# A change to a kernel

A Trainium2 kernel in raw Bass. Each change is traced through the code before it is run; then its result is given, and at the end why.

## The inputs

From the reference program:

~~~python
kernel_name = 'mk_xattn_ffn_d2_seqx_r8_87b434'
~~~

The reference program's inputs, by name, type and shape:

~~~text
x: float32 [32, 64, 512]
ctx_4096: float32 [32, 64, 512]
L0_xattn_Wq: float32 [512, 4096]
L0_xattn_bq: float32 [4096]
L0_xattn_Wkv: float32 [512, 2048]
L0_xattn_bkv: float32 [2048]
L0_xattn_Wo: float32 [4096, 512]
L0_xattn_bo: float32 [512]
L0_ffn_gate_w: float32 [512, 8]
L0_ffn_up_w: float32 [512, 1024]
L0_ffn_down_w: float32 [1024, 512]
L0_ffn_fc1_w: float32 [512, 256]
L0_ffn_fc2_w: float32 [256, 512]
L0_ffn_expert_w: float32 [256, 256]
L0_ffn_ln_gamma: float32 [512]
L0_ffn_ln_beta: float32 [512]
L1_xattn_wq: float32 [512, 512]
L1_xattn_wk: float32 [128, 512]
L1_xattn_wv: float32 [128, 512]
L1_xattn_wo: float32 [512, 512]
L1_xattn_ln_w: float32 [512]
L1_ffn_W_gate: float32 [512, 8]
L1_ffn_b_gate: float32 [8]
L1_ffn_W_e: float32 [8, 512, 512]
L1_ffn_b_e: float32 [8, 512]
~~~

## The kernel

This version passes the check below. Parts that the changes do not touch are left out, as marked.

~~~python
from collections import namedtuple
from contextlib import ExitStack
import concourse.bass as bass
from concourse import mybir
F32 = mybir.dt.float32
F16 = mybir.dt.float16
U32 = mybir.dt.uint32
ACT = mybir.ActivationFunctionType
ALU = mybir.AluOpType
AX = mybir.AxisListType
ds = bass.ds
P = 128
D = 512
KC = D // P
NTOK = 32 * 64
NT = NTOK // P
NC = 4
CH = NTOK // NC
TC = CH // P
BC = CH // 64
NG = 8
HG = 4
# ... lines 23 to 25 left out
NE = 8
EPS = 1e-5
WS = 64.0
# ... lines 29 to 35 left out
PASSES = ((0, 0), (0, 1), (1, 0))
# ... lines 37 to 43 left out
def build(nc, x, ctxT, wB, wX, biasB, bo, gam, bet, lnw, be, bg, w_split, out):
    with ExitStack() as stack:
        def sb(name, cols, dt=F16):
            return stack.enter_context(nc.sbuf_tensor(name, [P, cols], dt))[:, :]
        def sem(name):
            return stack.enter_context(nc.semaphore(name))
        banks = [stack.enter_context(nc.psum_tensor(f"bank{i}", [P, 512], F32))[:, :] for i in range(8)]
        banks16 = [b.bitcast(F16) for b in banks]
        X = sb("X", NT * D, F32).rearrange("p (t d) -> p t d", t=NT)
        CT = sb("CT", NC * 2 * KC * CH).rearrange("p (c s k n) -> p c s k n", c=NC, s=2, k=KC)
        R1 = sb("R1", 16384)
        R2 = sb("R2", 21504)
# ... lines 56 to 66 left out
        ystat = sb("ystat", 16, F32)
# ... lines 68 to 79 left out
        raw = R3.rearrange("p (s n) -> p s n", s=2)
# ... lines 81 to 85 left out
        XT = R1.rearrange("p (c s k n) -> p c s k n", c=NC, s=2, k=KC)
        GW = 10240
        WBq = [parts(R2, GW * i, KC, CH) for i in range(2)]
        WBkv = [parts(R2, GW * i + 4096, KC, 256) for i in range(2)]
        WBo = [parts(R2, GW * i + 6144, HG, D) for i in range(2)]
# ... lines 91 to 93 left out
        raw_o0 = R2[:, GW + 6144:GW + 10240].bitcast(F32)
# ... lines 95 to 106 left out
        T1 = parts(R4, 2048, KC, CH)
# ... lines 108 to 111 left out
        gamb, betb = R5[:, 0:D], R5[:, D:2 * D]
# ... lines 113 to 156 left out
        def early(n):
# ... lines 158 to 172 left out
        raw_in = [sem("raw_in0"), sem("raw_in1")]
        x_in = [sem(f"x_in{c}") for c in range(NC)]
        const_in, out_done = sem("const_in"), sem("out_done")
        be_in = {e: sem(f"be_in{e}") for e in range(0, NE, 2)}
        w_scaled, w_hi, w_lo = sem("w_scaled"), sem("w_hi"), sem("w_lo")
        w0_hi, w0_lo = sem("w0_hi"), sem("w0_lo")
        kv0_in, q0_in, o0_in, ctx0_in, bias_in = (sem(n) for n in ("kv0_in", "q0_in", "o0_in", "ctx0_in", "bias_in"))
        ctx_hi, ctx_lo = sem("ctx_hi"), sem("ctx_lo")
        id_zero, id_ready, bias_ready, bo_added = sem("id_zero"), sem("id_ready"), sem("bias_ready"), sem("bo_added")
        n_bn, n_mv, n_arg, n_ln, n_r0, n_a, n_a2, n_b, n_r = (sem("n_" + s) for s in "bn mv arg ln r0 a a2 b r".split())
        fx_in = [sem(f"fx_in{t}") for t in range(TC)]
        n_xn, n_hi, n_lo, n_turned, n_stored = (sem("n_" + s) for s in "xn hi lo turned stored".split())
        p_mm, p_hi, p_lo = sem("p_mm"), sem("p_hi"), sem("p_lo")
        s_mm, s_max, s_sub, s_exp, s_sum, s_rec, s_prob, s_phi, s_plo = (
            sem("s_" + s) for s in "mm max sub exp sum rec prob phi plo".split())
        t_in = [sem("t_in0"), sem("t_in1")]
        o_mm, o_hi, o_lo = sem("o_mm"), sem("o_hi"), sem("o_lo")
# ... lines 190 to 196 stand in the diff
        q_in, k_in, pr_in = [sem("q_in0"), sem("q_in1")], sem("k_in"), sem("pr_in")
        a_tq, a_tqev, a_tk, a_tkev = (sem("a_" + s) for s in "tq tqev tk tkev".split())
        b_s, b_max, b_sub, b_exp, b_sum, b_rec, b_phi, b_plo = (
            sem("b_" + s) for s in "s max sub exp sum rec phi plo".split())
        b_t, b_tev, b_o, b_on, b_ohi, b_olo = (sem("b_" + s) for s in "t tev o on ohi olo".split())
        a_to, a_toev, a_y, a_add = (sem("a_" + s) for s in "to toev y add".split())
        r_mm, r_lg, r_top, r_idx, r_f, r_m1, r_m2, r_mask = (sem("r_" + s) for s in "mm lg top idx f m1 m2 mask".split())
        e_mm, e_bias, e_rel, e_acc, x_done = (sem(s) for s in "e_mm e_bias e_rel e_acc x_done".split())
        z_ready = sem("z_ready")
        st_out = sem("st_out")
        z0_ready = sem("z0_ready")
        up_in, fc1_in, ex_in, dn_in, fc2_in = (sem(n) for n in ("up_in", "fc1_in", "ex_in", "dn_in", "fc2_in"))
        wq_in, wo_in = sem("wq_in"), sem("wo_in")
        we_in = [sem(f"we_in{e}") for e in range(NE)]
        waits_passed = sem("waits_passed")
        def alone(eng, sem_, value):
            eng.wait_ge(sem_, value)
            eng.sem_inc(waits_passed, 1)
# ... lines 215 to 223 left out
        def chunk_first(c):
            return c * TC + NT + TC + (1 if c == 2 else 0)
# ... lines 226 to 236 left out
        def _(sp):
            def x_chunk(c):
                sp.dma_start(X[:, c * TC:(c + 1) * TC, :],
                             x[c * CH:(c + 1) * CH, :].rearrange("(t p) d -> p t d", p=P)).then_inc(x_in[c], 16)
            def piece(k, src, conv_before):
                w(sp, w_lo, conv_before)
                n = src.shape[1]
                sp.dma_start(raw[:, kp(k), 0:n], src).then_inc(raw_in[kp(k)], 16)
# ... lines 245 to 248 left out
            sp.dma_start(raw[:, 1, :], ctxT[0]).then_inc(ctx0_in, 16)
# ... lines 250 to 253 left out
            sp.dma_start(raw[:, 0, :], ctxT[1]).then_inc(raw_in[0], 16)
            sp.dma_start(raw_o0, wB[0, :, 3072:5120]).then_inc(o0_in, 16)
            sp.dma_start(bob, bo.broadcast_to([P, D])).then_inc(const_in, 16)
            sp.dma_start(lnwT, lnw).then_inc(const_in, 16)
# ... lines 258 to 263 stand in the diff
            sp.wait_ge(ctx_lo, 2)
# ... lines 265 to 270 stand in the diff
            def spare(k, x, conv_before):
                piece(k, wX[ds(x, 1)].rearrange("a p n -> (a p) n") if not isinstance(x, int) else wX[x], conv_before)
            def store(x, conv):
                sp.wait_ge(w_lo, conv + 1)
                dst = w_split[ds(x, 1)].rearrange("a p n -> (a p) n") if not isinstance(x, int) else w_split[x]
# ... lines 276 to 296 left out
            sp.dma_start(gamb, gam.broadcast_to([P, D])).then_inc(const_in, 16)
            sp.dma_start(betb, bet.broadcast_to([P, D])).then_inc(const_in, 16)
# ... lines 299 to 306 left out
            sp.wait_ge(y_mm, 7 * 16)
# ... lines 308 to 312 left out
            sp.wait_ge(y_mm, 8 * 16)
# ... lines 314 to 404 left out
        def _(pool):
# ... lines 406 to 412 left out
            def split(conv, src, hi, lo, scale=WS, row_scale=None):
                if row_scale is None:
                    g.tensor_scalar(src, src, scale, 1.0, ALU.mult, ALU.mult).then_inc(w_scaled, 1)
                else:
                    for k in range(KC):
                        last = g.tensor_scalar(src[:, k * D:(k + 1) * D], src[:, k * D:(k + 1) * D],
                                               row_scale[:, k:k + 1], scale, ALU.mult, ALU.mult)
                    last.then_inc(w_scaled, 1)
                alone(pool, w_scaled, conv + 1)
                g.tensor_scalar(hi, src, 1.0, 1.0, ALU.mult, ALU.mult).then_inc(w_hi, 1)
                pool.wait_ge(w_hi, conv + 1)
                rest(src, hi, lo)
            def rest(src, hi, lo):
# ... lines 426 to 428 left out
                last.then_inc(w_lo, 1)
            def halves(region, off, total, start=0, n=None):
                n = total if n is None else n
                return region[:, off + start:off + start + n], region[:, off + total + start:off + total + start + n]
            FINE = 512
            def group_piece(k, slot, arrivals, par, j, src=None):
                alone(pool, raw_in[slot], arrivals * 16)
                off, n = ((0, 2048), (4096, 1024), (6144, 2048))[j]
                hi, lo = halves(R2, GW * par + off, n)
                split(k, raw[:, slot, 0:n] if src is None else src, hi, lo)
            def add_bo(c):
                pool.wait_ge(y_add, (c + 1) * TC)
                for t in range(c * TC, (c + 1) * TC):
                    g.tensor_tensor(X[:, t, :], X[:, t, :], bob, ALU.add).then_inc(bo_added, 1)
# ... lines 443 to 455 stand in the diff
                if row_scale is None:
                    g.tensor_scalar(src, src, WS, 1.0, ALU.mult, ALU.mult).then_inc(w_scaled, 1)
                else:
                    for k in range(KC):
                        last = g.tensor_scalar(src[:, k * D:(k + 1) * D], src[:, k * D:(k + 1) * D],
                                               row_scale[:, k:k + 1], WS, ALU.mult, ALU.mult)
                    last.then_inc(w_scaled, 1)
                if stored is not None:
                    alone(pool, st_out, stored * 16)
                alone(pool, w_scaled, conv + 1)
# ... lines 466 to 472 stand in the diff
            pool.wait_ge(const_in, 48)
            for c in range(NC):
                add_bo(c)
            pool.wait_ge(n_lo, NT)
            spare_piece(EX0, EX0 % 2, EX0 // 2 - 1, None, row_scale=lnwT)
            with pool.Fori(0, 3) as i:
                for par in range(2):
                    pool.wait_ge(y_mm, i * 32 + 16 * (par + 1))
# ... lines 481 to 484 left out
                            group_piece(conv, slot, arrivals, par, j)
                        else:
                            spare_piece(conv, slot, arrivals, i * 4 + (2 * par + j - 2))
# ... lines 488 to 499 stand in the diff
            g.memset(REST.ks[:, :, :, 3, :], 0.0).then_inc(z_ready, 1)
            g.memset(REST.qs[:, :, 3, :], 0.0).then_inc(z_ready, 1)
            pool.wait_ge(z_ready, 3)
# ... lines 503 to 507 left out
            def add_experts(n):
                for e in range(1, NE):
# ... lines 510 to 512 left out
                    g.tensor_tensor(acc, acc, tmp[:, e % 2, :], ALU.add).then_inc(e_acc, 1)
                pool.wait_ge(e_acc, n * (NE - 1) + NE - 1)
                xt = X[:, ds(n, 1), :].rearrange("p a d -> p (a d)")
                g.tensor_tensor(xt, xt, acc, ALU.add).then_inc(x_done, 1)
# ... lines 517 to 519 left out
        def newton(dve, s, k, n, sem_r0, sem_a, sem_a2, sem_b, sem_r):
            v_, r0, a_, b_, r_ = (s[:, m * k:(m + 1) * k] for m in (0, 2, 3, 4, 5))
            dve.wait_ge(sem_r0, n + 1)
            if k == 1:
                dve.sem_inc(sem_a, 1)
                nc.vector.tensor_scalar(b_, v_, r0, r0, ALU.mult, ALU.mult).then_inc(sem_a2, 1)
            else:
                nc.vector.tensor_tensor(a_, v_, r0, ALU.mult).then_inc(sem_a, 1)
                dve.wait_ge(sem_a, n + 1)
                nc.vector.tensor_tensor(b_, a_, r0, ALU.mult).then_inc(sem_a2, 1)
            dve.wait_ge(sem_a2, n + 1)
            nc.vector.tensor_scalar(a_, b_, -0.5, 1.5, ALU.mult, ALU.add).then_inc(sem_b, 1)
            dve.wait_ge(sem_b, n + 1)
            if k == 1:
                nc.vector.tensor_scalar(r_, r0, a_, None, ALU.mult).then_inc(sem_r, 1)
            else:
                nc.vector.tensor_tensor(r_, r0, a_, ALU.mult).then_inc(sem_r, 1)
# ... lines 537 to 542 left out
        cbn = cstat[:, 0:24].rearrange("p (t k) -> p t k", t=TC)
        cmv = cstat[:, 24:32].rearrange("p (t k) -> p t k", t=TC)
        croot = cstat[:, 32:56]
        def chunk_stats(dve, c, tile):
            for t in range(TC):
                nc.vector.bn_stats(cbn[:, t, :], tile(t)).then_inc(n_bn, 1)
            chunk_var(dve, c)
        def chunk_var(dve, c, first=None):
            first = c * TC if first is None else first
            for t in range(TC):
                alone(dve, n_bn, first + (t + 1))
                nc.vector.bn_aggr(cmv[:, t, :], cbn[:, t, :]).then_inc(n_mv, 1)
            dve.wait_ge(n_mv, first + TC)
            nc.vector.tensor_scalar(croot[:, 0:TC], cmv[:, :, 1], EPS, None, ALU.add).then_inc(n_arg, 1)
        def chunk_root(act, c):
            root(act, croot, TC, c, n_arg, n_ln, n_r0)
        def chunk_newton(dve, c):
            newton(dve, croot, TC, c, n_r0, n_a, n_a2, n_b, n_r)
# ... lines 561 to 573 left out
        def tile_turn(pe, n, par, bank, stored):
            pe.wait_ge(n_lo, n + 1)
            w(pe, n_stored, stored)
            for sk in range(2 * KC):
                last = pe.transpose(banks16[bank][:, sk * P:(sk + 1) * P],
                                    xs[:, par, sk // KC, (sk % KC) * P:(sk % KC + 1) * P], ident)
            last.then_inc(n_turned, 1)
        def tile_store(act, n, bank, dst):
            act.wait_ge(n_turned, n + 1)
            nc.scalar.activation(dst, banks16[bank][:, 0:2 * KC * P].rearrange("p (a n) -> p a n", a=2 * KC),
                                 ACT.Copy).then_inc(n_stored, 1)
# ... lines 585 to 602 left out
        def x_tile(n):
            return X[:, n, :] if isinstance(n, int) else X[:, ds(n, 1), :].rearrange("p a d -> p (a d)")
        @block.tensor
        def _(pe):
            pe.wait_ge(id_ready, 1)
            def group3(dst, pairs, incs, needs={}):
                m = len(pairs) * len(PASSES)
                k = 0
                for a, b in pairs:
                    if k // len(PASSES) in needs:
                        pe.wait_ge(*needs[k // len(PASSES)])
# ... lines 614 to 619 left out
            def b_proj(s, c, par, j, place=None):
                n = s * 6 + (j if place is None else place)
                w(pe, p_lo, n - 1)
                if isinstance(s, int) and 0 < s < NC and j == 4:
                    pe.wait_ge(ctx_lo, s + 1)
# ... lines 625 to 630 left out
                else:
# ... lines 632 to 635 left out
                    last.then_inc(p_mm, 1)
# ... lines 637 to 643 left out
            def b_pv(s, jb):
                pe.wait_ge(t_in[jb // 2], (s + 1) * 16)
                if jb == 0:
                    pe.wait_ge(p_lo, s * 6 + 6)
                if jb >= 2:
                    pe.wait_ge(o_lo, s * 4 + jb - 1)
                elif not (isinstance(s, int) and s == 0):
# ... lines 651 to 655 left out
                        last = pe.matmul(out_v[:, :, bb, :], V[:, b, p, :],
                                         PTb[:, b * 256:(b + 1) * 256], start=(p == 0), stop=(p == 1))
                last.then_inc(o_mm, 1)
# ... lines 659 to 665 stand in the diff
                                           lambda p, h=h: WBo[par][:, p, h, :]) for h in range(HG)], y_mm)
            def bank_read(c, q):
                kind, m = JOBS[q]
# ... lines 669 to 672 left out
            def ffn_job(c, q):
# ... lines 674 to 678 left out
                wt, src, n = {UP: (Wup, T1, KC), FC1: (Wfc1, T1, KC), EX: (Wex, xlT, 2)}[kind]
                if q == 5:
                    for t in range(TC):
                        mm = group3(banks[5][:, t * NE:(t + 1) * NE],
                                    [(lambda p, k=k: T1[:, p, k, t * P:(t + 1) * P],
                                      lambda p, k=k: Wg0[:, p, k, :]) for k in range(KC)], None)
                    mm.then_inc(g_mm, 1)
                    pe.wait_ge(u_lo, c * 12 + 4)
                group3(banks[q % 2], [(lambda p, k=k: wt[:, p, k, m * P:(m + 1) * P], lambda p, k=k: src[:, p, k, :])
                                      for k in range(n)], u_mm)
# ... lines 689 to 698 stand in the diff
                        b_out(s - 1, par if c > 0 else 1 - par, t)
                if last:
                    for t in range(TC):
# ... lines 702 to 714 left out
                    pe.wait_ge(n_stored, norm + TC)
                    return
                def proj(j):
                    b_proj(s + 1, (c + 1) % NC, par if c < NC - 1 else 1 - par, j)
                if split is not None:
                    pe.wait_ge(w_lo, split)
# ... lines 721 to 730 left out
                proj(4)
                b_pv(s, 2)
                b_pv(s, 3)
                proj(5)
                if early:
                    for t in range(TC):
                        b_out(s, par, t)
                        if t % 2 == 0:
                            turn(t)
# ... lines 740 to 760 stand in the diff
                for k in range(8):
                    split = i * 10 + (conv_of_group(2 + k // NC, 2) + 1) if k % NC == NC - 1 else None
                    b_step(i * 8 + (NC + k), k % NC, 1 - k // NC, False, None, split)
            for s in range(28, 32):
                b_step(s, s % NC, 1, s == 31, NT if s == 31 else None)
            def ffn_down(c, t):
                if t >= 2:
                    pe.wait_ge(f_y, c * TC + t - 1)
                tt = slice(t * P, (t + 1) * P)
                if t == 0 and isinstance(c, int):
# ... lines 771 to 780 left out
            def ffn_chunk(c):
                ahead = c == 2
                for q in range(12):
# ... lines 784 to 786 left out
                    if ahead and q == 9:
                        pe.wait_ge(wq_in, 32)
                        pe.wait_ge(wo_in, 16)
                        pe.wait_ge(f_y, c * TC)
                        project(0, ctx_tile(0), T20)
                for t in range(TC):
# ... lines 793 to 796 left out
                    if ahead and t == 2:
                        pe.wait_ge(z0_ready, 3)
# ... lines 799 to 804 left out
            def project(n, ctx_t, tt):
                pl = home(n)
                if n < 3:
                    pe.wait_ge(n_stored, attn_turn(n) + 1)
# ... lines 809 to 1003 left out
                expert(n, e, T2[n % 2])
        @block.scalar
        def _(act):
# ... lines 1007 to 1013 stand in the diff
            w0_part(WBkv[0][:, 0].rearrange("p k n -> p (k n)"), raw_kv0)
# ... lines 1015 to 1020 stand in the diff
                alone(act, p_mm, s * 6 + (j if place is None else place) + 1)
                if j < 4:
                    sc.activation(qT[:, 0, :, j, :], banks[j % 2].rearrange("p (b l) -> p b l", l=64), ACT.Identity, bias=bias_col(g * HG, j)).then_inc(p_hi, 1)
                elif j == 4:
                    sc.activation(kT[:, 0, :], banks[0], ACT.Identity, bias=bias_col(g, 32)).then_inc(p_hi, 1)
                else:
                    v = banks[1].rearrange("p (t d) -> p t d", t=TC)
                    for odd in range(2):
                        for half in range(2):
                            last = sc.activation(V[64 * half:64 * half + 64, odd:BC:2, 0, :],
                                                 v[64 * odd:64 * odd + 64], ACT.Copy, scale=UN)
                    last.then_inc(p_hi, 1)
# ... lines 1033 to 1036 left out
            def b_step(s, g, gn, last, norm=None):
                def proj(j):
                    if not last:
                        proj_hi(s + 1, gn, j)
                def hi(t):
                    if norm is not None:
                        tile_hi(act, norm + t, t % 2, xnB[:, t % 2, :])
                def turned_x(t):
# ... lines 1045 to 1051 stand in the diff
                    sc.activation(e, e, ACT.Exp, scale=SC0).then_inc(s_exp, 1)
                def phi(hf):
                    act.wait_ge(s_prob, s * 2 + hf + 1)
                    w(act, t_in[hf], s * 16)
                    sc.activation(PPb[:, 8 * hf:8 * hf + 8, 0, :], Eb[:, 8 * hf:8 * hf + 8, :], ACT.Copy).then_inc(s_phi, 1)
# ... lines 1057 to 1061 left out
                if last:
# ... lines 1063 to 1077 left out
                    hi(2)
                    hi(3)
                    turned_x(2)
                    turned_x(3)
                    return
                early = isinstance(s, int) and s < NC - 1
# ... lines 1084 to 1114 stand in the diff
                turned_x(1)
                hi(3)
                turned_x(2)
                turned_x(3)
            def q0_half(h):
                cols = slice(256 * h, 256 * h + 256)
                w0_part(WBq[0][:, 0, :, cols], raw_q0.rearrange("p (k n) -> p k n", k=KC)[:, :, cols])
# ... lines 1122 to 1126 left out
            proj_hi(0, 0, 4, 0)
            x_turned(0, 0)
            tile_hi(act, 2, 0, xnB[:, 0, :])
            x_turned(1, 1)
            tile_hi(act, 3, 1, xnB[:, 1, :])
            q0_half(1)
# ... lines 1133 to 1151 stand in the diff
                b_step(s, 0, (s + 1) // NC, False, (s + 2) * TC if s < 2 else None)
            for i in range(3):
                for k in range(8):
# ... lines 1155 to 1157 left out
            act.wait_ge(y_mm, NG * NC * TC)
            def y_root(n):
                root(act, ystat[:, 8:14], 1, n, y_arg, y_ln, y_r0)
            def job(c, q):
                kind, m = JOBS[q]
                act.wait_ge(u_mm, c * 12 + q + 1)
                if kind == UP:
                    sc.activation(rel[:, m % 2, :], banks[q % 2], ACT.Relu, scale=UN).then_inc(u_rel, 1)
                    act.wait_ge(u_sq, c * 8 + m + 1)
                    sc.activation(hT[:, 0, m, :], h32, ACT.Copy).then_inc(u_hi, 1)
                else:
                    dst = (xlT if kind == FC1 else eoT)[:, 0, m, :]
                    sc.activation(dst, banks[q % 2], ACT.Copy, scale=UN).then_inc(u_hi, 1)
            def ffn_chunk(c):
# ... lines 1172 to 1188 left out
                def hi(t):
                    w(act, fx_in[t], c * 16)
                    tile_hi(act, n + t, t, rel[:, t % 2, :], (attn_turn(0) + 1 if ahead else attn_turn(0)) if t == 0 else 0)
# ... lines 1192 to 1296 left out
            def attn_step(n):
                more, norm = n < NT - 1, n < NT - 2
# ... lines 1299 to 1319 left out
            def ffn_last(c):
# ... lines 1321 to 1325 left out
                act.wait_ge(w_lo, LAST_CONV)
# ... lines 1327 to 1364 left out
        def _(dve):
# ... lines 1366 to 1368 left out
            def lo_of(n, t):
                tile_lo(dve, n, t % 2, xnB[:, t % 2, :])
            def w0_rest(n, dst, src, hi):
# ... lines 1372 to 1380 stand in the diff
                        WBq[0][:, 0, :, cols])
            dve.wait_ge(x_in[0], 16)
            chunk_stats(dve, 0, x_tile)
            chunk_newton(dve, 0)
            xn_of(0, 0, x_tile(0))
            xn_of(1, 1, x_tile(1))
            lo_of(0, 0)
            lo_of(1, 1)
            xn_of(2, 2, x_tile(2))
# ... lines 1390 to 1395 left out
            def lo(dst, src, bias, hi, done):
                v.scalar_tensor_tensor(out=dst, in0=src, scalar=bias, in1=hi, op0=ALU.add, op1=ALU.subtract).then_inc(done, 1)
            def proj_lo(s, g, j, place=None):
                dve.wait_ge(p_hi, s * 6 + (j if place is None else place) + 1)
                if j < 4:
                    lo(qT[:, 1, :, j, :], banks[j % 2].rearrange("p (b l) -> p b l", l=64), bias_col(g * HG, j), qT[:, 0, :, j, :], p_lo)
                elif j == 4:
                    lo(kT[:, 1, :], banks[0], bias_col(g, 32), kT[:, 0, :], p_lo)
                else:
                    vv = banks[1].rearrange("p (t d) -> p t d", t=TC)
                    for odd in range(2):
                        h = slice(64 * odd, 64 * odd + 64)
                        last = v.scalar_tensor_tensor(out=V[0:64, odd:BC:2, 1, :], in0=vv[h], scalar=UN,
                                                      in1=V[h, odd:BC:2, 0, :], op0=ALU.mult, op1=ALU.subtract)
                    last.then_inc(p_lo, 1)
            def b_step(s, c, g, gn, last, norm=None, first_again=False):
                first = None if norm is None else norm % NT
                def stats():
                    if isinstance(s, int) and s == NG * NC - 2:
                        chunk_stats(dve, NC, x_tile)
                    elif norm is not None:
# ... lines 1417 to 1422 stand in the diff
                def xlo(t):
                    if norm is not None:
                        lo_of(norm + t, t)
                def proj(j):
                    if not last:
                        proj_lo(s + 1, gn, j)
                def blocks(hf):
                    return slice(8 * hf, 8 * hf + 8)
                def wide(cols):
                    return cols.unsqueeze(2).to_broadcast([P, 8, 64])
                def shift(hf):
# ... lines 1434 to 1436 left out
                    v.tensor_reduce(smx[:, blocks(hf)], S, AX.X, ALU.max).then_inc(s_max, 1)
                    dve.wait_ge(s_max, n)
                    v.tensor_tensor(Eb[:, blocks(hf), :], S, wide(smx[:, blocks(hf)]), ALU.subtract).then_inc(s_sub, 1)
                def prob(hf):
                    n = s * 2 + hf + 1
                    sums, recs = smx[:, 16 + 8 * hf:24 + 8 * hf], smx[:, 32 + 8 * hf:40 + 8 * hf]
                    dve.wait_ge(s_exp, n)
                    v.tensor_reduce(sums, Eb[:, blocks(hf), :], AX.X, ALU.add).then_inc(s_sum, 1)
                    dve.wait_ge(s_sum, n)
                    v.reciprocal(recs, sums).then_inc(s_rec, 1)
                    dve.wait_ge(s_rec, n)
                    v.scalar_tensor_tensor(out=Eb[:, blocks(hf), :], in0=Eb[:, blocks(hf), :], scalar=PS,
                                           in1=wide(recs), op0=ALU.mult, op1=ALU.mult).then_inc(s_prob, 1)
                def plo(hf):
                    dve.wait_ge(s_phi, s * 2 + hf + 1)
                    v.tensor_tensor(PPb[:, blocks(hf), 1, :], Eb[:, blocks(hf), :], PPb[:, blocks(hf), 0, :],
                                    ALU.subtract).then_inc(s_plo, 1)
                def olo(jb):
                    dve.wait_ge(o_hi, s * 4 + jb + 1)
                    cols = slice(jb * P, (jb + 1) * P)
                    lo(oT[:, 1, :, cols], banks[6 + jb % 2].rearrange("p (h n) -> p h n", h=HG), bias_col(g, 40),
                       oT[:, 0, :, cols], o_lo)
                def add(s, c, t):
                    dve.wait_ge(y_mm, s * 4 + t + 1)
# ... lines 1461 to 1463 left out
                    v.scalar_tensor_tensor(out=xt, in0=banks[6 + t % 2], scalar=UN2, in1=xt,
                                           op0=ALU.mult, op1=ALU.add).then_inc(y_add, 1)
                if last:
# ... lines 1467 to 1490 left out
                    xlo(3)
                    for t in range(1, TC):
                        add(s, c, t)
                    return
                early = isinstance(s, int) and s < 2
                def add_last(t):
                    if not (isinstance(s, int) and s <= 2):
                        add(s - 1, (c - 1) % NC, t)
                shift(0)
# ... lines 1500 to 1542 stand in the diff
                    xlo(2)
                    add(s, c, 1)
                    xnorm(3)
                    xlo(3)
                    add(s, c, 2)
                    add(s, c, 3)
            dve.wait_ge(bias_ready, 1)
# ... lines 1550 to 1571 stand in the diff
                for k in range(8):
                    b_step(i * 8 + (NC + k), k % NC, i * 2 + (1 + k // NC), i * 2 + (1 + (k + 1) // NC), False,
                           first_again=k == 0)
# ... lines 1575 to 1577 left out
            dve.wait_ge(const_in, 80)
            def y_tile(n):
                return y_last if isinstance(n, int) and n == NT - 1 else yn
            def y_stats(n):
                dve.wait_ge(f_y, n + 1)
                v.bn_stats(ystat[:, 0:6], y_tile(n)).then_inc(y_bn, 1)
                alone(dve, y_bn, n + 1)
                v.bn_aggr(ystat[:, 6:8], ystat[:, 0:6]).then_inc(y_mv, 1)
                dve.wait_ge(y_mv, n + 1)
                v.tensor_scalar(ystat[:, 8:9], ystat[:, 7:8], EPS, None, ALU.add).then_inc(y_arg, 1)
# ... lines 1588 to 1602 stand in the diff
                    w(dve, f_y, c * TC)
                if kind == UP:
                    dve.wait_ge(u_rel, c * 8 + m + 1)
                    w(dve, u_lo, c * 12 + q)
                    v.tensor_tensor(h32, rel[:, m % 2, :], rel[:, m % 2, :], ALU.mult).then_inc(u_sq, 1)
                    dve.wait_ge(u_hi, c * 12 + q + 1)
                    v.tensor_tensor(hT[:, 1, m, :], h32, hT[:, 0, m, :], ALU.subtract).then_inc(u_lo, 1)
                else:
                    dst = xlT if kind == FC1 else eoT
                    dve.wait_ge(u_hi, c * 12 + q + 1)
                    v.scalar_tensor_tensor(out=dst[:, 1, m, :], in0=banks[q % 2], scalar=UN,
                                           in1=dst[:, 0, m, :], op0=ALU.mult, op1=ALU.subtract).then_inc(u_lo, 1)
            def gate_sums(c):
                alone(dve, g_mm, c + 1)
                for t in range(TC):
                    mm = v.max(m8[:, t * NE:(t + 1) * NE], banks[5][:, t * NE:(t + 1) * NE])
                mm.then_inc(g_top, 1)
                dve.wait_ge(g_top, c + 1)
                for t in range(TC):
                    mm = v.tensor_scalar(rsum[:, t:t + 1], m8[:, t * NE:t * NE + 1],
                                         m8[:, t * NE + 1:t * NE + 2], UN2, ALU.add, ALU.mult)
                mm.then_inc(g_sum, 1)
            def y_of(c, t):
# ... lines 1626 to 1629 left out
                dve.wait_ge(f_mm, n * 2 + 2)
                part = y_last if n == NT - 1 else h32
                v.tensor_scalar(part, banks[bf], rsum[:, t:t + 1], None, ALU.mult).then_inc(f_rt, 1)
                dve.wait_ge(f_rt, n + 1)
                v.scalar_tensor_tensor(out=y_tile(n), in0=banks[bd], scalar=UN, in1=part, op0=ALU.mult, op1=ALU.add).then_inc(f_y, 1)
            def ffn_chunk(c):
                ahead = c == 2
                for q in range(12):
# ... lines 1638 to 1648 left out
                    if 7 <= q < 11:
                        v.bn_stats(cbn[:, q - 7, :], x_tile(c * TC + TC + (q - 7))).then_inc(n_bn, 1)
# ... lines 1651 to 1656 left out
                def xnorm(t):
                    chunk_xn(dve, m + t, t, x_tile(c * TC + TC + t), rel)
                def xlo(t):
                    tile_lo(dve, m + t, t, rel[:, t % 2, :], 0)
# ... lines 1661 to 1806 left out
            def attn_step(n, odd):
                more, norm = has(n, -1), has(n, -2)
# ... lines 1809 to 1950 left out
~~~

## The check

Each version is built for the chip and then run in the instruction-level simulator with its race detector on. The run must end, and the outputs must be finite and agree with the reference within bounds. A version can fail by a data race, a semaphore race, a deadlock, NaN or inf, wrong values, a read of memory that it has not written, or a refusal by the build. The simulator fills memory that was never written with NaN and refuses most reads of bytes that still belong to an earlier tile.

## Change 1, to the kernel above

~~~diff
--- before.py
+++ after.py
@@ -190,7 +190,7 @@
         y_mm, y_add = sem("y_mm"), sem("y_add")
         u_mm, u_rel, u_sq, u_hi, u_lo = (sem("u_" + s) for s in "mm rel sq hi lo".split())
         g_mm, g_top, g_sum = sem("g_mm"), sem("g_top"), sem("g_sum")
-        f_mm, f_rt, f_y, f_t, f_g, f_b, f_add = (sem("f_" + s) for s in "mm rt y t g b add".split())
+        f_mm, f_rt, f_y, f_g, f_b, f_add = (sem("f_" + s) for s in "mm rt y g b add".split())
         y_bn, y_mv, y_arg, y_ln, y_r0, y_a, y_a2, y_b, y_r = (sem("y_" + s) for s in "bn mv arg ln r0 a a2 b r".split())
         a_q, a_qhi, a_qlo, a_kv, a_kvhi, a_klo, a_kdup = (sem("a_" + s) for s in "q qhi qlo kv kvhi klo kdup".split())
         fn_in, an_in = sem("fn_in"), sem("an_in")
@@ -258,6 +258,7 @@
             sp.dma_start(bgb, bg.broadcast_to([P, NE])).then_inc(const_in, 16)
             for c in range(2, NC):
                 x_chunk(c)
+            sp.wait_ge(raw_in[0], 16)
             sp.dma_start(raw_kv1, wB[1, :, 2048:3072]).then_inc(raw_in[0], 16)
             sp.wait_ge(ctx_lo, 1)
             sp.dma_start(raw[:, 1, :], ctxT[2]).then_inc(raw_in[1], 16)
@@ -265,6 +266,7 @@
             sp.wait_ge(ctx_hi, 2)
             sp.dma_start(raw[:, 0, :], ctxT[3]).then_inc(raw_in[0], 16)
             sp.wait_ge(ctx_lo, 3)
+            sp.wait_ge(p_lo, 15)
             sp.dma_start(raw[:, 1, :], wB[1, :, 0:2048]).then_inc(raw_in[1], 16)
             piece(9, wB[1, :, 3072:5120], 9)
             sp.wait_ge(ctx_lo, NC)
@@ -443,13 +445,25 @@
             pool.wait_ge(id_ready, 2)
             g.memset(V[64:P, :, 1, :], 0.0).then_inc(z_ready, 1)
             pool.wait_ge(z_ready, 1)
+            def ctx_rest(c):
+                pool.wait_ge(ctx_hi, c + 1)
+                CH_, CL_ = (CT[:, c, p].rearrange("p k n -> p (k n)") for p in range(2))
+                for a in range(0, KC * CH, FINE):
+                    q = slice(a, a + FINE)
+                    last = g.tensor_tensor(CL_[:, q], raw[:, (c + 1) % 2, q], CH_[:, q], ALU.subtract)
+                last.then_inc(ctx_lo, 1)
+            ctx_rest(0)
             pool.wait_ge(bias_in, 16)
             g.tensor_scalar(biases, biases, WS, 1.0, ALU.mult, ALU.mult).then_inc(bias_ready, 1)
             pool.wait_ge(bias_ready, 1)
             pool.wait_ge(w0_lo, 3)
             pool.wait_ge(ctx_lo, 1)
             for counted in (w_scaled, w_hi, w_lo):
-                pool.sem_inc(counted, 7)
+                pool.sem_inc(counted, 6)
+            ctx_rest(1)
+            pool.wait_ge(ctx_lo, 2)
+            pool.wait_ge(o0_in, 16)
+            split(6, raw_o0, *halves(R2, 6144, 2048))
             def spare_piece(conv, slot, arrivals, stored, row_scale=None):
                 alone(pool, raw_in[slot], arrivals * 16)
                 src, hi, lo = raw[:, slot, :], staged[:, 0:2048], staged[:, 2048:4096]
@@ -466,7 +480,7 @@
                 g.tensor_scalar(hi, src, 1.0, 1.0, ALU.mult, ALU.mult).then_inc(w_hi, 1)
                 pool.wait_ge(w_hi, conv + 1)
                 rest(src, hi, lo)
-            pool.wait_ge(p_lo, 6)
+            pool.wait_ge(y_mm, 2)
             group_piece(7, 0, 2, 1, 1, raw_kv1)
             group_piece(8, 1, 2, 1, 0)
             group_piece(9, 1, 3, 1, 2)
@@ -488,12 +502,26 @@
             for m in range(3):
                 conv = EXL + m
                 spare_piece(conv, conv % 2, conv // 2 - 1, NX - 3 + m)
+            def add_beta(c):
+                for t in range(TC):
+                    pool.wait_ge(n_xn, (NT if c == 0 else chunk_first(c - 1)) + t + 1)
+                    x = X[:, c * TC + t, :]
+                    if c > 0 or t > 0:
+                        pool.wait_ge(f_b, c * TC + t)
+                    g.tensor_tensor(x, x, betb, ALU.add).then_inc(f_b, 1)
             pool.wait_ge(y_mm, 8 * 16)
             g.memset(TILE0.ks[:, :, :, 3, :], 0.0).then_inc(z0_ready, 1)
             g.memset(TILE0.qs[:, :, 3, :], 0.0).then_inc(z0_ready, 1)
+            pool.wait_ge(z0_ready, 2)
+            pool.wait_ge(const_in, 80)
+            for c in range(NC - 1):
+                add_beta(c)
+            pool.wait_ge(f_b, TC * (NC - 1))
             pool.wait_ge(n_lo, attn_stat(0) + 1)
-            pool.wait_ge(z0_ready, 2)
             g.memset(TILE0.V[64:P, :, 1, :], 0.0).then_inc(z0_ready, 1)
+            pool.wait_ge(z0_ready, 3)
+            add_beta(NC - 1)
+            pool.wait_ge(f_b, NT)
             pool.wait_ge(u_mm, 12 * NC)
             pool.wait_ge(g_mm, NC)
             pool.wait_ge(u_sq, 8 * NC)
@@ -659,7 +687,7 @@
             def b_out(s, par, t):
                 pe.wait_ge(o_lo, s * 4 + (3 if t == 0 else 4))
                 if isinstance(s, int) and s == 0 and t == 0:
-                    pe.wait_ge(w0_lo, 4)
+                    pe.wait_ge(w_lo, 7)
                 if t >= 2:
                     pe.wait_ge(y_add, s * 4 + t - 1)
                 group3(banks[6 + t % 2], [(lambda p, h=h: oT[:, p, h, t * P:(t + 1) * P],
@@ -689,10 +717,14 @@
             def b_step(s, c, par, last, norm=None, split=None):
                 def turn(t):
                     if norm is not None:
-                        tile_turn(pe, norm + t, t % 2, 2 + t % 2, norm + t - 1)
+                        tile_turn(pe, norm + t, t % 2, 4 + t % 2, norm + t - 1)
                 pe.wait_ge(p_lo, 6 if isinstance(s, int) and s == 0 else s * 6 + 5)
                 b_scores(s, 0)
                 b_scores(s, 1)
+                if isinstance(s, int) and s == 0:
+                    for t in (2, 3):
+                        tile_turn(pe, TC + t, t % 2, 4 + t % 2, TC + t - 1)
+                    pe.wait_ge(n_stored, 2 * TC)
                 early = isinstance(s, int) and s < 2
                 def out(t):
                     if not (isinstance(s, int) and s <= 2):
@@ -740,21 +772,29 @@
                             turn(t + 1)
                     pe.wait_ge(n_stored, norm + TC)
             pe.wait_ge(w0_lo, 1)
-            pe.wait_ge(ctx_lo, 1)
+            pe.wait_ge(ctx_hi, 1)
             pe.wait_ge(z_ready, 1)
+            turns = [(sa, sb_) for half in range(2) for sa, sb_ in PASSES if sb_ == half]
+            for m, (sa, sb_) in enumerate(turns):
+                if sb_ == 1:
+                    pe.wait_ge(ctx_lo, 1)
+                for k in range(KC):
+                    last = pe.matmul(banks[0], WBkv[0][:, sa, k, 0:P], CT[:, 0, sb_, k, :], start=(m == 0 and k == 0),
+                                     stop=(m == len(turns) - 1 and k == KC - 1))
+            last.then_inc(p_mm, 1)
             for place, j in enumerate(FIRST):
+                if place == 0:
+                    continue
                 if place == 2:
                     for t in range(TC):
-                        tile_turn(pe, t, t % 2, 2 + t % 2, t - 1)
+                        tile_turn(pe, t, t % 2, 4 + t % 2, t - 1)
                     pe.wait_ge(n_stored, TC)
                     pe.wait_ge(w0_lo, 2)
                 if place == 4:
                     pe.wait_ge(w0_lo, 3)
                 b_proj(0, 0, 0, j, place)
-                if place >= 4:
-                    for t in (0, 1) if place == 4 else (2, 3):
-                        tile_turn(pe, TC + t, t % 2, 2 + t % 2, TC + t - 1)
-            pe.wait_ge(n_stored, 2 * TC)
+            for t in (0, 1):
+                tile_turn(pe, TC + t, t % 2, 4 + t % 2, TC + t - 1)
             for s in range(NC):
                 b_step(s, s, 0, False, (s + 2) * TC if s < 2 else None, conv_of_group(1, 2) + 1 if s == NC - 1 else None)
             for i in range(3):
@@ -1007,7 +1047,7 @@
             sc = nc.scalar
             act.preload_act_table_set("natural_log_exp_and_others")
             def x_turned(n, t):
-                tile_store(act, n, 2 + t % 2, XT[:, n // TC, :, :, t * P:(t + 1) * P].rearrange("p s k n -> p (s k) n"))
+                tile_store(act, n, 4 + t % 2, XT[:, n // TC, :, :, t * P:(t + 1) * P].rearrange("p s k n -> p (s k) n"))
             def w0_part(dst, src):
                 sc.activation(dst, src, ACT.Copy, scale=WS).then_inc(w0_hi, 1)
             act.wait_ge(kv0_in, 16)
@@ -1015,6 +1055,9 @@
             act.wait_ge(ctx0_in, 16)
             sc.activation(CT[:, 0, 0].rearrange("p k n -> p (k n)"), raw[:, 1, :], ACT.Copy).then_inc(ctx_hi, 1)
             chunk_root(act, 0)
+            def ctx_part(c):
+                act.wait_ge(raw_in[(c - 1) % 2], (16, 16, 48)[c - 1])
+                sc.activation(CT[:, c, 0].rearrange("p k n -> p (k n)"), raw[:, (c - 1) % 2, :], ACT.Copy).then_inc(ctx_hi, 1)
             def bias_col(g, a):
                 return biases[:, ds(g + a, 1)] if not isinstance(g, int) else biases[:, g + a:g + a + 1]
             def proj_hi(s, g, j, place=None):
@@ -1045,7 +1088,7 @@
                     if norm is not None and norm < NT:
                         x_turned(norm + t, t)
                     elif norm is not None:
-                        tile_store(act, norm + t, 2 + t % 2, T1[:, :, :, t * P:(t + 1) * P].rearrange("p s k n -> p (s k) n"))
+                        tile_store(act, norm + t, 4 + t % 2, T1[:, :, :, t * P:(t + 1) * P].rearrange("p s k n -> p (s k) n"))
                 def exp(hf):
                     act.wait_ge(s_sub, s * 2 + hf + 1)
                     e = Eb[:, 8 * hf:8 * hf + 8, :]
@@ -1084,31 +1127,32 @@
                 exp(0)
                 exp(1)
                 if early:
+                    phi(0)
                     proj(0)
-                phi(0)
-                phi(1)
-                if early:
+                    phi(1)
                     proj(1)
-                    act.wait_ge(raw_in[s % 2], (32, 16, 48)[s])
-                    sc.activation(CT[:, s + 1, 0].rearrange("p k n -> p (k n)"), raw[:, s % 2, :], ACT.Copy).then_inc(ctx_hi, 1)
                     turn(0)
                     turn(1)
                 else:
+                    phi(0)
+                    phi(1)
                     proj(0)
                     turn(0)
                     turn(1)
                     proj(1)
                 proj(2)
-                if norm is not None:
-                    chunk_root(act, norm // TC)
                 proj(3)
                 o_part(s, g, 0)
                 o_part(s, g, 1)
-                hi(0)
+                if norm is not None:
+                    chunk_root(act, norm // TC)
                 proj(4)
-                hi(1)
                 o_part(s, g, 2)
                 o_part(s, g, 3)
+                hi(0)
+                hi(1)
+                if norm is not None:
+                    ctx_part(s + 2)
                 proj(5)
                 turned_x(0)
                 hi(2)
@@ -1133,19 +1177,18 @@
             x_turned(2, 2)
             x_turned(3, 3)
             proj_hi(0, 0, 5, 1)
+            proj_hi(0, 0, 0, 2)
+            ctx_part(1)
+            proj_hi(0, 0, 1, 3)
             chunk_root(act, 1)
-            proj_hi(0, 0, 0, 2)
-            act.wait_ge(o0_in, 16)
-            w0_part(WBo[0][:, 0].rearrange("p k n -> p (k n)"), raw_o0)
             tile_hi(act, 4, 0, xnB[:, 0, :])
             tile_hi(act, 5, 1, xnB[:, 1, :])
-            proj_hi(0, 0, 1, 3)
+            proj_hi(0, 0, 2, 4)
+            proj_hi(0, 0, 3, 5)
             x_turned(4, 0)
             tile_hi(act, 6, 0, xnB[:, 0, :])
             x_turned(5, 1)
             tile_hi(act, 7, 1, xnB[:, 1, :])
-            proj_hi(0, 0, 2, 4)
-            proj_hi(0, 0, 3, 5)
             x_turned(6, 2)
             x_turned(7, 3)
             for s in range(NC):
@@ -1372,9 +1415,6 @@
                 dve.wait_ge(w0_hi, n)
                 v.scalar_tensor_tensor(out=dst, in0=src, scalar=WS, in1=hi, op0=ALU.mult, op1=ALU.subtract).then_inc(w0_lo, 1)
             w0_rest(1, WBkv[0][:, 1].rearrange("p k n -> p (k n)"), raw_kv0, WBkv[0][:, 0].rearrange("p k n -> p (k n)"))
-            dve.wait_ge(ctx_hi, 1)
-            v.tensor_tensor(CT[:, 0, 1].rearrange("p k n -> p (k n)"), raw[:, 1, :],
-                            CT[:, 0, 0].rearrange("p k n -> p (k n)"), ALU.subtract).then_inc(ctx_lo, 1)
             def q0_rest(h):
                 cols = slice(256 * h, 256 * h + 256)
                 w0_rest(2 + h, WBq[0][:, 1, :, cols], raw_q0.rearrange("p (k n) -> p k n", k=KC)[:, :, cols],
@@ -1417,6 +1457,8 @@
                         if norm < NT:
                             dve.wait_ge(x_in[norm // TC], 16)
                         chunk_stats(dve, norm // TC, lambda t: x_tile(first + t))
+                def bn(t):
+                    v.bn_stats(cbn[:, t, :], x_tile(first + t)).then_inc(n_bn, 1)
                 def xnorm(t):
                     if norm is not None:
                         xn_of(norm + t, t, x_tile(first + t))
@@ -1500,43 +1542,57 @@
                 shift(1)
                 prob(0)
                 if isinstance(s, int) and s < NC - 1:
+                    prob(1)
                     proj(0)
+                    plo(0)
+                    plo(1)
+                    proj(1)
+                    if early:
+                        dve.wait_ge(x_in[norm // TC], 16)
+                        bn(0)
+                        bn(1)
+                    proj(2)
+                    if early:
+                        bn(2)
+                        bn(3)
+                    proj(3)
+                    olo(0)
+                    olo(1)
+                    if early:
+                        chunk_var(dve, norm // TC)
+                    proj(4)
+                    if early:
+                        chunk_newton(dve, norm // TC)
+                    olo(2)
+                    olo(3)
+                    xnorm(0)
+                    xnorm(1)
+                    xlo(0)
+                    xlo(1)
+                    if early:
+                        dve.wait_ge(ctx_hi, s + 3)
+                        v.tensor_tensor(CT[:, s + 2, 1].rearrange("p k n -> p (k n)"), raw[:, (s + 1) % 2, :],
+                                        CT[:, s + 2, 0].rearrange("p k n -> p (k n)"), ALU.subtract).then_inc(ctx_lo, 1)
+                    proj(5)
                 else:
                     add_last(0)
-                prob(1)
-                add_last(1)
-                plo(0)
-                plo(1)
-                if not (isinstance(s, int) and s < NC - 1):
+                    prob(1)
+                    add_last(1)
+                    plo(0)
+                    plo(1)
                     proj(0)
-                add_last(2)
-                add_last(3)
-                if isinstance(s, int) and s < NC - 1:
+                    add_last(2)
+                    add_last(3)
+                    stats()
                     proj(1)
-                    dve.wait_ge(ctx_hi, s + 2)
-                    v.tensor_tensor(CT[:, s + 1, 1].rearrange("p k n -> p (k n)"), raw[:, s % 2, :],
-                                    CT[:, s + 1, 0].rearrange("p k n -> p (k n)"), ALU.subtract).then_inc(ctx_lo, 1)
-                if isinstance(s, int) and s < 2:
                     proj(2)
-                    stats()
-                else:
-                    stats()
-                    if not (isinstance(s, int) and s < NC - 1):
-                        proj(1)
-                    proj(2)
-                proj(3)
-                if norm is not None:
-                    chunk_newton(dve, norm // TC)
-                xnorm(0)
-                xnorm(1)
-                olo(0)
-                olo(1)
-                proj(4)
-                xlo(0)
-                xlo(1)
-                olo(2)
-                olo(3)
-                proj(5)
+                    proj(3)
+                    olo(0)
+                    olo(1)
+                    proj(4)
+                    olo(2)
+                    olo(3)
+                    proj(5)
                 if early:
                     xnorm(2)
                     add(s, c, 0)
@@ -1550,22 +1606,21 @@
             proj_lo(0, 0, 4, 0)
             q0_rest(1)
             proj_lo(0, 0, 5, 1)
+            proj_lo(0, 0, 0, 2)
             dve.wait_ge(x_in[1], 16)
             chunk_stats(dve, 1, lambda t: x_tile(TC + t))
-            proj_lo(0, 0, 0, 2)
+            proj_lo(0, 0, 1, 3)
             chunk_newton(dve, 1)
             xn_of(4, 0, x_tile(4))
             xn_of(5, 1, x_tile(5))
-            proj_lo(0, 0, 1, 3)
             lo_of(4, 0)
             lo_of(5, 1)
+            proj_lo(0, 0, 2, 4)
+            proj_lo(0, 0, 3, 5)
             xn_of(6, 2, x_tile(6))
             xn_of(7, 3, x_tile(7))
-            proj_lo(0, 0, 2, 4)
             lo_of(6, 2)
             lo_of(7, 3)
-            proj_lo(0, 0, 3, 5)
-            w0_rest(4, WBo[0][:, 1].rearrange("p k n -> p (k n)"), raw_o0, WBo[0][:, 0].rearrange("p k n -> p (k n)"))
             for s in range(NC):
                 b_step(s, s, 0, (s + 1) // NC, False, (s + 2) * TC if s < 2 else None)
             with dve.Fori(0, 3) as i:
@@ -1588,15 +1643,13 @@
             def y_norm(n):
                 newton(dve, ystat[:, 8:14], 1, n, y_r0, y_a, y_a2, y_b, y_r)
                 y = y_tile(n)
-                v.tensor_scalar(y, y, ystat[:, 6:7], ystat[:, 13:14], ALU.subtract, ALU.mult).then_inc(f_t, 1)
-                dve.wait_ge(f_t, n + 1)
-                v.tensor_tensor(y, y, gamb, ALU.mult).then_inc(f_g, 1)
+                v.scalar_tensor_tensor(out=y, in0=y, scalar=ystat[:, 6:7], in1=gamb, op0=ALU.subtract, op1=ALU.mult).then_inc(f_g, 1)
             def y_add_to_x(n):
                 y = y_tile(n)
                 dve.wait_ge(f_g, n + 1)
-                v.tensor_tensor(y, y, betb, ALU.add).then_inc(f_b, 1)
                 dve.wait_ge(f_b, n + 1)
-                v.tensor_tensor(x_tile(n), x_tile(n), y, ALU.add).then_inc(f_add, 1)
+                v.scalar_tensor_tensor(out=x_tile(n), in0=y, scalar=ystat[:, 13:14], in1=x_tile(n),
+                                       op0=ALU.mult, op1=ALU.add).then_inc(f_add, 1)
             def job(c, q):
                 kind, m = JOBS[q]
                 if q == 0:
~~~

### Trace

**Step 1. Hunks in order.**
- `f_t` is dropped.
- SP: a `raw_in[0]>=16` wait goes before `raw_kv1`, and a `p_lo>=15` wait goes before `wB[1, :, 0:2048]`.
- Pool: `ctx_rest(0)` and `ctx_rest(1)` write CT lows; the counts are seeded with 6; `split(6)` handles `raw_o0`; `p_lo>=6` becomes `y_mm>=2`.
- Pool: `add_beta` adds `betb` to X and increments `f_b`; the `z0_ready` waits move.
- PE: `b_out` waits `w_lo>=7`; turns use banks 4/5; tiles 6 and 7 turn inside step 0; the first K projection is written out.
- ACT: stores read banks 4/5; `ctx_part(c)` is new; phi, proj, root and hi are reordered; the `WBo` part is gone.
- DVE: the `ctx_lo` 1 write and `w0_rest(4)` are removed; `bn` is new; `b_step` is reordered; the y normalisation is fused.

**Step 2. Producers of `ctx_lo`.** Pool gives 1 and 2. DVE gives 3 in step 0 and 4 in step 1, after `ctx_hi` s+3. Could DVE increment before pool's second? DVE's `proj(4)` of step 0 needs `p_hi`, hence the PE product guarded by `pe.wait_ge(ctx_lo, s + 1)`, which is 2 for s=1. The pool increment therefore comes first.

**Step 3. Raw slot contents.** `ctxT[0]` is in slot 1, read by ACT and by `ctx_rest(0)`, index (0+1)%2=1. `ctxT[2]` overwrites slot 1 after `ctx_lo>=1`, and pool's read has ended by then; ACT's read precedes `ctx_hi` 1, which pool waited on. `ctxT[1]` is in slot 0; `ctxT[3]` follows `ctx_lo>=2` and `ctx_hi>=2`. `wB[1]` into slot 1 follows `ctx_lo>=3`. The bytes are ordered.

**Step 4. Values of `raw_in[1]`.** `ctxT[2]` brings 16, waited on by `ctx_part(2)`. `wB[1]` brings 32, issued after `ctx_lo>=3`, which follows that wait. `piece(9)` brings 48 after `w_lo>=9`, which follows pool's wait for 32 in piece 8. Each level has one producer in flight.

**Step 5. Values of `raw_in[0]`.** `ctxT[1]` gives 16. SP now waits for 16, then issues `raw_kv1`, which gives 32. Then SP waits `ctx_lo` 1, issues `ctxT[2]`, waits `ctx_lo` 2 and `ctx_hi` 2, and issues `ctxT[3]`, which gives 48. Does anything order the end of `raw_kv1` before the start of `ctxT[3]`?

In the old text ACT waited `(32, 16, 48)[s]`, so 32, before the second `ctx_hi`. SP's `ctx_hi>=2` wait therefore carried the arrival of `raw_kv1`. Now `ctx_part(1)` waits `(16, 16, 48)[0]` = 16. `ctx_hi` 2 then needs `ctxT[1]` only. `ctx_lo` 2 comes from `ctx_rest(1)`, which waits on `ctx_hi` 2, `w0_lo` 3 and the bias; none of these involves `raw_kv1`. SP's own new wait stands before `raw_kv1` is issued.

So `raw_kv1` and `ctxT[3]` can be in flight together on one semaphore. The wait for an intermediate value is `group_piece(7, 0, 2, 1, 1, raw_kv1)`: `alone(pool, raw_in[slot], arrivals * 16)`, that is 32. It can be met by 16 from `ctxT[1]` plus 16 from `ctxT[3]`, or by any mixture.

**Step 6. Does `y_mm>=2` close it?** Pool reaches the wait after two output tiles of step 0. Those need `w_lo>=7`, `o_lo` of step 0 and the step-0 products. Step 1's weights are still group 0, so none reads `raw_kv1`. ACT's wait for 48 is in step 1's `ctx_part(3)`, and neither of the first two output tiles depends on it. Same-queue issue does not help: the Trainium skill's DMA page says completion is not FIFO per issuing engine, and that two DMAs in flight sharing one semaphore can satisfy the earlier one's wait with the later one's increments. The suspicion stands. In ordinary timing `raw_kv1` lands long before, so values would likely be right; the ordering defect is on the semaphore.

**Step 7. Deadlock at `p_lo>=15`?** DVE reaches 12 after step 0 and 15 after `proj(2)` of step 1. Step 1 needs `ctx_lo` 2, y adds of step 0, and `w_lo` 7. Pool gets 7 from seed 6 plus `split(6)`, whose `alone(w_scaled, 7)` matches 6+1. It needs no `wB[1]` before then. `ctx_part(3)` needs `ctxT[3]`, which is issued before the `p_lo` wait. No cycle.

**Step 8. Start-up order.** ACT runs `proj_hi` places 2 and 3, root 1, tile_hi 4 and 5, places 4 and 5, then x_turned 4. DVE runs place 2, stats, place 3, newton, xn 4 and 5, lo, then places 4 and 5. These interleave. PE turns 4 and 5 after place 5, then 6 and 7 after the scores, which need `p_lo>=6`; DVE reaches that before xn 6 and 7. The hand-written K projection has 3×4 matmuls, starts at m=0,k=0, stops at the last, and waits `ctx_lo` 1 before the low half. Its `WBkv` high and low parts are covered by `w0_lo>=1`.

**Step 9. Banks 4 and 5.** Transposes and `tile_store` agree on 4+t%2. `b_scores` is left out, so its banks are not judged here; bank 0/1 and 6/7 users are untouched.

**Step 10. `b_step` on DVE and ACT, s=0.** DVE order: prob 0 and 1, proj 0, plo 0 and 1, proj 1. ACT order: phi 0, proj 0, phi 1, proj 1. Progress holds. `chunk_var(dve, 2)` waits `n_bn` 9..12, as four `bn` calls supply. Root sits between `o_part` 1 and proj 4; DVE's `chunk_var` precedes its proj 4 and newton follows it. ACT's hi 0 and 1 follow `o_part` 3; DVE's xnorm follows olo 3. At s=2 norm is None, so these helpers do nothing.

**Step 11. Beta and fusion.** x + ((y−mean)·gam)·r + beta is the same value. Pool adds beta after `n_xn` for the tile, so the normalised read is past; DVE waits `f_b` n+1. Chunks 0 to 2 reach `f_b` 12 before the `n_lo` wait placed in chunk 2's attention work. `ystat[:, 13:14]` is written by newton; its tail is left out.

**Step 12. Weighing.** The remaining places close or rest on unseen lines. The removed 32-level wait leaves pool's `raw_in[0]>=32` satisfiable by `ctxT[3]` in place of `raw_kv1`. The new SP wait for 16 guards only the previous pair. The forecast is a semaphore race on `raw_in[0]`, with some chance that the detector accepts this run's arrival order.

Verdict before the run: it fails with a semaphore race (chance of passing: 36 in 100).

### Result

The version failed with a semaphore race.

~~~text
SemaphoreRace: Pool (I-637) waits for semaphore $100 raw_in0 >= 32, which can be met by SP (I-66) (incremented it to 32) and also by SP (I-71) (incremented it to 48): on hardware the wait may pass after either.
~~~

## Trying a fix

Step 5 found this fault. Pool I-637 is the `raw_in[0]` wait for 32 in `group_piece(7, ...)`; I-66 (to 32) is the `raw_kv1` load, I-71 (to 48) is `ctxT[3]`. The repair makes SP wait for 32 before issuing `ctxT[3]`.

~~~diff
--- before.py
+++ after.py
@@ -265,4 +265,5 @@
             sp.wait_ge(ctx_lo, 2)
             sp.wait_ge(ctx_hi, 2)
+            sp.wait_ge(raw_in[0], 32)
             sp.dma_start(raw[:, 0, :], ctxT[3]).then_inc(raw_in[0], 16)
             sp.wait_ge(ctx_lo, 3)
~~~

With `raw_kv1` complete before `ctxT[3]` starts, the increment to 48 is ordered after those that Pool's wait for 32 counts. The new wait depends only on loads SP has already issued, so it cannot close a cycle, and no count or space total changes. The printed `raw_in[1]` loads are already ordered. A second fault may remain in the moved transposes on banks 4 and 5 or the reordered steps, which partly rest on left-out lines. Chance of passing: 83 in 100.

The patched version passed the check.

The pass confirms the fault and the cure: `ctxT[3]` is now issued only once `raw_kv1` has completed, so Pool's wait has one meaning. It is given up that these two loads overlap. ACT's `ctx_part(1)` waiting for 32 would restore the old order, but hold its copy for a load that it does not read; a semaphore for `raw_kv1` alone, with the later counts on `raw_in[0]` lowered by 16, would keep the overlap. Neither was run. The patched version was not run on a chip.

## Why change 1 failed

A wait for a count races with an increment it did not count only when that increment is ordered neither after the wait nor after the increments it counted. The Trainium skill's DMA page gives the reason: each of a DMA's engines posts its own +1, so a later load can fill an earlier one's count, with stale partitions observed on trn2.

Before the change ACT's `(32, 16, 48)[s]` gave that order, through SP's `ctx_hi` wait. On a chip, Pool could split `raw_kv1` before all of it landed: engines that have finished both loads post two increments each, and these can stand in for engines that have finished neither.

The trace in hindsight. The forecast of failure was right. Step 5 decided it, and step 6 rightly found that `y_mm>=2` does not order the two loads. Step 12's doubt whether the detector would accept the arrival order is settled: the message cites both increments.

Step 9 left the banks of `b_scores` open. Its remark that the users of bank 0 are untouched is false: the change writes the first K projection into `banks[0]` anew, as step 8 describes. The two forms that step 11 calls the same value are equal only up to rounding. Step 11 placed the `n_lo` wait by guess, since `attn_stat` and the rest of the attention work are left out, and it left the tail of `newton` unread. The patched version's pass settles these for the simulator's run only.

To carry over. When a change lowers a consumer's wait value on a shared DMA semaphore, check whether that wait was also what kept the next load from being issued before the previous one completed; an SP wait placed before the earlier load does not replace it. If it was, order the next load again, after the previous load's increments or after the wait that counts them.
